# A change to a kernel

A Trainium2 kernel in raw Bass. Each change is traced through the code before it is run; then its result is given, and at the end why.

## The inputs

The reference program's inputs, by name, type and shape:

~~~text
x: float32 [32, 112, 256]
ctx_1024: float32 [32, 375, 256]
L0_attn_Wq: float32 [256, 256]
L0_attn_bq: float32 [256]
L0_attn_Wk: float32 [256, 256]
L0_attn_bk: float32 [256]
L0_attn_Wv: float32 [256, 256]
L0_attn_bv: float32 [256]
L0_attn_Wo: float32 [256, 256]
L0_attn_bo: float32 [256]
L0_xattn_Wq: float32 [256, 256]
L0_xattn_bq: float32 [256]
L0_xattn_Wk: float32 [256, 256]
L0_xattn_bk: float32 [256]
L0_xattn_Wv: float32 [256, 256]
L0_xattn_bv: float32 [256]
L0_xattn_Wo: float32 [256, 256]
L0_xattn_bo: float32 [256]
L0_ffn_w_gate: float32 [768, 256]
L0_ffn_w_up: float32 [768, 256]
L0_ffn_w_down: float32 [256, 768]
~~~

## The kernel

This version passes the check below. Parts that the changes do not touch are left out, as marked.

~~~python
from contextlib import ExitStack
import numpy as np
import concourse.bass as bass
from concourse import mybir
F32 = mybir.dt.float32
F32R = mybir.dt.float32r
BF16 = mybir.dt.bfloat16
I16 = mybir.dt.int16
U16 = mybir.dt.uint16
ALU = mybir.AluOpType
ACT = mybir.ActivationFunctionType
AX = mybir.AxisListType
B, L, S, D = 32, 112, 375, 256
H, HD = 16, 16
P = 128
KT = D // P
OCT, QUAD = 8, 4
NC = 3
C = S // NC
SP = S + 1
# ... lines 21 to 26 stand in the diff
F = 768
FT = F // P
GT = 4 * L
NG = B * L // GT
QBLK = 32
QMAX = 2.0 ** 15 - 1.0
WMAX = 2.0 ** 3 - 1.0
TINY = 1e-12
SIGQ = 65536.0
LOW = 15
HIGH = -16
STAGES = 7
FIRST = 1 - STAGES
LOOP_FROM = 2
LOOP_PAIRS = (B - STAGES - LOOP_FROM) // 2
LOOP_TO = LOOP_FROM + 2 * LOOP_PAIRS
WORK_USES = (
    (("Ks", 4), ("Qx", 2), ("PT1", 3), ("Qs", 4), ("ctxT0", 3), ("ctxT1", 3), ("AVs1", 3), ("Os", 3),
# ... lines 45 to 62 left out
class Batch:
    def __init__(self, pair, off):
        self.pair, self.off = pair, off
        self.par = off % 2
# ... lines 67 to 69 left out
    def back(self, d):
        return Batch(self.pair, self.off - d)
    def exists(self):
        return self.looped or 0 <= self.off < B
    def times(self, per, more=0):
        fixed = per * self.off + more
        return self.pair * (2 * per) + fixed if self.looped else fixed
# ... lines 77 to 92 left out
def wait(eng, sem, value):
    if isinstance(value, int) and value <= 0:
        return
    eng.wait_ge(sem, value)
def decoder(nc, a, out, x2_dram):
    with ExitStack() as persist:
# ... lines 99 to 103 left out
        wT = {n: [keep(f"{n}T_{p}", [P, KT, F], F32R) for p in ("hi", "lo")] for n in ("w_up", "w_gate")}
        w_down = keep("w_down", [P, KT, F])
        with ExitStack() as scope:
            constants = AttentionConstants(scope, nc, a, x2T_all)
            quantise_weights(nc, a, ident, wT, w_down, constants)
            attention(nc, a, ident, x2T_all, xmax_all, x2_dram, constants)
        feed_forward(nc, out, x2_dram, ident, x2T_all, xmax_all, wT, w_down)
class AttentionConstants:
    def __init__(self, ctx, nc, a, x2T_all):
        def sb(name, shape, dt=F32):
            return ctx.enter_context(nc.sbuf_tensor(name, shape, dt))
        self.a = a
        self.const_ld = ctx.enter_context(nc.semaphore("const_ld"))
        self.cleared = ctx.enter_context(nc.semaphore("alibi_cleared"))
        names = ("aWq", "aWk", "aWv", "aWo", "xWq", "xWk", "xWv", "xWo")
        early = {"xWk": 0, "xWv": KT * D}
        w = {n: sb(n, [P, KT, D]) for n in names if n not in early}
        for n, at in early.items():
            w[n] = x2T_all[:, 0, at:at + KT * D].rearrange("p (k n) -> p k n", k=KT)
        split = {n: [sb(f"{n}_{p}", [P, KT, D], F32R) for p in ("hi", "lo")] for n in ("xWk", "xWv")}
# ... lines 124 to 130 stand in the diff
        alibi_l = sb("alibi_l", [P, L], BF16)
        alibi_r = sb("alibi_r", [P, KT, QW], BF16)
        columns = {"abq": "a_bq", "abk": "a_bk", "abv": "a_bv", "xbq": "x_bq", "xbk": "x_bk"}
# ... lines 134 to 140 stand in the diff
    def load_weights(self, eng, names):
        for n in names:
            eng.dma_start(self.w[n] if n in self.early else self.w[n][:],
                          self.a[n].rearrange("(k p) n -> p k n", p=P)).then_inc(self.const_ld, 16)
    def load_columns(self, eng):
        for n, src in self.columns.items():
            eng.dma_start(self.bcol[n][:], self.a[src].rearrange("(m p) -> p m", p=P),
                          allow_slow_non_contiguous=True).then_inc(self.const_ld, 16)
    def load_rows(self, eng):
        for n, src in self.rows.items():
            eng.dma_start(self.brow[n][:], self.a[src].rearrange("(o n) -> o n", o=1).broadcast_to([P, D]))\
                .then_inc(self.const_ld, 16)
        for dst, src in ((self.mask8, "mask8"), (self.even_odd, "even_odd"), (self.sel_raw, "sel")):
            eng.dma_start(dst if src == "sel" else dst[:], self.a[src]).then_inc(self.const_ld, 16)
    def clear_alibi(self, pool):
        pool.memset(self.alibi_l[:], 0.0).then_inc(self.cleared, 1)
        pool.memset(self.alibi_r[:], 0.0).then_inc(self.cleared, 1)
    def load_alibi(self, eng):
        eng.wait_ge(self.cleared, 2)
        terms = self.a["alibi_r"].rearrange("r (t q n) -> r t q n", t=KT, q=2)
        for q in range(2):
            rows = slice(HALF_ROWS * q, HALF_ROWS * q + 6)
            eng.dma_start(self.alibi_l[rows], self.a["alibi_l"]).then_inc(self.const_ld, 16)
            eng.dma_start(self.alibi_r[rows], terms[:, :, q]).then_inc(self.const_ld, 16)
def quantise_weights(nc, a, ident, wT, w_down, constants):
    NB = KT * F // QBLK
    with ExitStack() as ctx:
        def sb(name, shape, dt=F32):
            return ctx.enter_context(nc.sbuf_tensor(name, shape, dt))
        def sem(name):
            return ctx.enter_context(nc.semaphore(name))
# ... lines 172 to 178 left out
        bank = [ctx.enter_context(nc.psum_tensor(f"wbank{p}", [P, BANK], F32)) for p in range(2)]
# ... lines 180 to 186 left out
        def _(sp):
            for n in load_order:
                sp.dma_start(raw[n][:].rearrange("p (t b) e -> p t (b e)", t=a[n].shape[0] // P),
                             a[n].rearrange("(t p) i -> p t i", p=P)).then_inc(loaded[n], 16)
            sp.dma_start(ident[:], a["ident"]).then_inc(ident_ld, 16)
            constants.load_weights(sp, constants.names)
        @block.vector
        def _(dve):
            def lo_half(f):
                n, k, h = order[f // N_FILLS], (f // 2) % KT, f % 2
                cols = slice(h * HALF, (h + 1) * HALF)
# ... lines 198 to 200 left out
            for e, n in enumerate(load_order):
# ... lines 202 to 205 left out
                dve.tensor_scalar(scale[n][:], scale[n][:], 1.0 / WMAX, TINY, ALU.mult, ALU.max).then_inc(step_done, 1)
# ... lines 207 to 209 left out
                dve.tensor_tensor(quant[n][:], raw[n][:],
                                  inverse[n][:].rearrange("p (b o) -> p b o", o=1).broadcast_to([P, NB, QBLK]),
                                  ALU.mult).then_inc(step_done, 1)
                dve.wait_ge(step_done, 4 * e + 4)
                dst = value[n][:] if n in value else w_down[:].rearrange("p t (b e) -> p (t b) e", e=QBLK)
                dve.tensor_tensor(dst, quant[n][:],
                                  scale[n][:].rearrange("p (b o) -> p b o", o=1).broadcast_to([P, NB, QBLK]),
                                  ALU.mult).then_inc(value_done, 1)
# ... lines 218 to 223 left out
        def _(pool):
            constants.clear_alibi(pool)
        @block.scalar
        def _(act):
            constants.load_columns(act)
            constants.load_rows(act)
            constants.load_alibi(act)
# ... lines 231 to 236 left out
        def _(pe):
            pe.wait_ge(ident_ld, 16)
            for f in range(2 * N_FILLS):
                e, k, h = f // N_FILLS, (f // 2) % KT, f % 2
                pe.wait_ge(value_done, (1, 3)[e])
                if f >= 2:
                    pe.wait_ge(lo_done, f - 1)
                rows = value[order[e]][:].rearrange("p (t b) e -> p t (b e)", t=FT)
                for j in range(FT // 2):
                    ins = pe.transpose(bank[f % 2][:, j * P:(j + 1) * P],
                                       rows[:, h * (FT // 2) + j, k * P:(k + 1) * P], ident[:])
                ins.then_inc(turned, 1)
def attention(nc, a, ident, x2T_all, xmax_all, x2_dram, constants):
    with ExitStack() as ctx:
        def sb(name, shape, dt=F32):
            return ctx.enter_context(nc.sbuf_tensor(name, shape, dt))
# ... lines 253 to 259 stand in the diff
        x_in = [sb(f"x_in{p}", [L, D]) for p in range(2)]
        ctx_in = [sb(f"ctx_in{p}", [C, NC, D]) for p in range(2)]
# ... lines 262 to 272 stand in the diff
        PsT = sb("PsT", [L, H, L])
        nmax_s = sb("nmax_s", [L, H])
        Zs = sb("Zs", [L, H])
        rZs = sb("rZs", [L, H])
        rZrep = sb("rZrep", [L, KT, OCT, HD])
        evenT = sb("evenT", [P, KT, L])
        sumT = sb("sumT", [P, KT, L])
        attnT = sb("attnT", [P, KT, L])
        xb = sb("xb", [L, D])
        r1 = sb("r1", [L, D])
        x1 = sb("x1", [L, D])
        x1T = sb("x1T", [P, KT, L])
        x1b = [sb(f"x1b{p}", [L, D]) for p in range(2)]
        nmax_c = [sb(f"nmax_c{p}", [C, P]) for p in range(2)]
        nmaxT = [sb(f"nmaxT{p}", [P, SP // NC + 1], F32R) for p in range(2)]
        Px = [sb(f"Px{p}", [C, OCT, L]) for p in range(2)]
        Zc = [sb(f"Zc{p}", [C, OCT]) for p in range(2)]
        rZc = [sb(f"rZc{p}", [C, OCT]) for p in range(2)]
        Vn = [sb(f"Vn{p}", [C, OCT, HD]) for p in range(2)]
        evenX = sb("evenX", [P, KT, L])
        OxT = sb("OxT", [P, KT, L])
        r2 = sb("r2", [L, D])
        x2 = sb("x2", [L, D])
        carrier = sb("carrier", [1, 1])
        stats = [sb(f"stats{p}", [L, 6]) for p in range(2)]
        mv = [sb(f"mv{p}", [L, 2]) for p in range(2)]
        vare = [sb(f"vare{p}", [L, 1]) for p in range(2)]
        rstd = [sb(f"rstd{p}", [L, 1]) for p in range(2)]
        score = [ctx.enter_context(nc.psum_tensor(f"score{p}", [P, 2, BANK], F32)) for p in range(2)]
# ... lines 302 to 308 stand in the diff
        filled = [sem(f"filled{p}") for p in range(2)]
        drained = [sem(f"drained{p}") for p in range(2)]
        ctx_hi, kx_hi, ks_hi, qs_hi, qx_hi = (sem(n) for n in ("ctx_hi", "kx_hi", "ks_hi", "qs_hi", "qx_hi"))
        kbd_done, qbd_done = sem("kbd_done"), sem("qbd_done")
        scores_s, nmax_s_done, exp_s = sem("scores_s"), sem("nmax_s_done"), sem("exp_s")
        rz_s, rzrep_s, even_s, sum_s = sem("rz_s"), sem("rzrep_s"), sem("even_s"), sem("sum_s")
        scores_c, nmax_c_done, nmaxT_done = sem("scores_c"), sem("nmax_c_done"), sem("nmaxT_done")
        nmaxT_copied, shifted, exp_c = sem("nmaxT_copied"), sem("shifted"), sem("exp_c")
        z_c, rz_c, vn_done, av_done = sem("z_c"), sem("rz_c"), sem("vn_done"), sem("av_done")
        even_x, oxT_done, xmax_done = sem("even_x"), sem("oxT_done"), sem("xmax_done")
        xb_done, x1b_done = sem("xb_done"), sem("x1b_done")
        bn_done = [sem(f"bn_done{p}") for p in (1, 2)]
        mv_done = [sem(f"mv_done{p}") for p in (1, 2)]
        var_done = [sem(f"var_done{p}") for p in (1, 2)]
        rstd_done = [sem(f"rstd_done{p}") for p in (1, 2)]
        x1_done, x2_done, x2T_copied, x2_saved = sem("x1_done"), sem("x2_done"), sem("x2T_copied"), sem("x2_saved")
        x_dram, ctx_dram = a["x"], a["ctx"]
        def iterations(eng, step):
            for i in range(FIRST, LOOP_FROM):
                step(*stages(0, i))
            with eng.Fori(0, LOOP_PAIRS) as r:
                step(*stages(r, LOOP_FROM))
# ... lines 331 to 343 left out
        def wait_drain(eng, *uses):
            for bank, (n, use) in latest_of_banks(uses):
                eng.wait_ge(drained[bank], n.fills(use) + 1)
        block = ctx.enter_context(nc.Block())
        @block.sync
        def _(sp):
            def load_x(n):
                wait(sp, xb_done, n.back(2).times(1, 1))
                sp.dma_start(x_in[n.par][:], x_dram[bass.ds(n.times(1), 1)].rearrange("o l d -> (o l) d"))\
                    .then_inc(x_ld[n.par], 16)
            def load_ctx(n):
                wait_fill(sp, (n.back(2), "ctxT1"))
                sp.dma_start(ctx_in[n.par][:],
                             ctx_dram[bass.ds(n.times(1), 1)].rearrange("o (c s) d -> s (o c) d", c=NC))\
                    .then_inc(ctx_ld[n.par], 16)
            def save_x2(n):
# ... lines 360 to 368 stand in the diff
            iterations(sp, step)
            sp.wait_ge(x2_saved, 16 * B)
        @block.gpsimd
        def _(pool):
            pool.memset(half[:], -0.5).then_inc(consts, 1)
            for h in range(2):
# ... lines 375 to 401 stand in the diff
            def add_output_bias(n):
                wait_fill(pool, (n, "xT"))
                wait_drain(pool, (n.back(1), "Os"))
                pool.tensor_tensor(xb[:], x_in[n.par][:], brow["abo"][0:L, :], ALU.add).then_inc(xb_done, 1)
            def add_output_bias_2(n):
                pool.wait_ge(x1_done, n.times(1, 1))
                wait_drain(pool, (n.back(2), "Ox"))
                pool.tensor_tensor(x1b[n.par][:], x1[:], brow["xbo"][0:L, :], ALU.add).then_inc(x1b_done, 1)
# ... lines 410 to 424 stand in the diff
            iterations(pool, step)
        @block.scalar
        def _(act):
            act.wait_ge(const_ld, constants.LOADED)
            act.activation(warm[:, 0:1], mask8[:, 0:1], ACT.Exp)
            for n in ("xWk", "xWv"):
                act.activation(split[n][0][:], w[n], ACT.Copy).then_inc(consts, 1)
            act.activation(sel[:], sel_raw, ACT.Copy).then_inc(consts, 1)
            def exp_self(n, t):
                act.wait_ge(nmax_s_done, n.times(KT, t + 1))
                wait_fill(act, (n.back(1), f"PT{2 * t + 1}"))
                wait(act, rz_s, n.back(1).times(KT, t + 1))
                slot = SLOT_OF[f"S{t}"]
                for h in range(OCT):
                    g = OCT * t + h
                    ins = act.activation(Ps[:, g, :], score[slot][0:L, h // QUAD, (h % QUAD) * L:(h % QUAD + 1) * L],
                                         ACT.Exp, bias=nmax_s[:, g:g + 1], accum_out=Zs[:, g:g + 1])
                ins.then_inc(exp_s, 1)
            def exp_cross(n, u):
                act.wait_ge(shifted, n.times(NU, u + 1))
                wait(act, av_done, n.times(NU, u - 1))
                act.activation(Px[u % 2][:].rearrange("s (q h) l -> s q (h l)", q=2),
                               score[SLOT_OF[f"C{u}"]][0:C, :, 0:QW], ACT.Exp).then_inc(exp_c, 1)
            def copy_max(n, u):
                act.wait_ge(nmaxT_done, n.times(NU, u + 1))
                wait(act, shifted, n.times(NU, u - 1))
                act.activation(nmaxT[u % 2][:, 0:C], maxT[:, 0:C], ACT.Copy).then_inc(nmaxT_copied, 1)
            def hi_with_bias(n, use, dst, bias, done):
                wait_fill(act, (n, use))
                for m in range(KT):
                    ins = act.activation(dst[:, m, :], work[WORK_OF[use]][:, m * L:(m + 1) * L], ACT.Identity,
                                         bias=bias[:, m:m + 1])
                ins.then_inc(done, 1)
            def hi_queries_self(n):
# ... lines 459 to 468 stand in the diff
                wait_fill(act, (n, use), *((n.back(1), r) for r in readers))
                act.activation(dst, work[b][0:rows_, 0:cols], ACT.Copy).then_inc(drained[b], 1)
            def copy_xT(n):
                drain_copy(n, "xT", xT[:].rearrange("p k l -> p (k l)"), P, KT * L, ("Ks", "Qs", "Vs"))
            def copy_x1T(n):
                drain_copy(n, "x1T", x1T[:].rearrange("p k l -> p (k l)"), P, KT * L, ("Qx",))
            def copy_x2T(n):
                b = WORK_OF["x2T"]
                wait_fill(act, (n, "x2T"))
                act.activation(x2T_all[:, :, bass.ds(n.times(L), L)],
                               work[b][:, 0:KT * L].rearrange("p (k l) -> p k l", k=KT), ACT.Copy)\
                    .then_inc(drained[b], 1)
            def copy_values_self(n):
                drain_copy(n, "Vs", Vs[:], L, D, ("AVs1",))
            def copy_probs(n, j):
                drain_copy(n, f"PT{j}", PsT[:, QUAD * j:QUAD * (j + 1), :].rearrange("k h q -> k (h q)"), L, QW,
                           (f"AVs{j // 2}",))
            def even_self(n, t):
                use = f"AVs{t}"
                wait_fill(act, (n, use))
                wait(act, sum_s, n.back(1).times(KT, t + 1))
                act.activation(evenT[:, t, :], work[WORK_OF[use]][:, 0:L], ACT.Copy,
                               scale=even_odd[:, 0:1]).then_inc(even_s, 1)
            def even_cross(n):
                act.wait_ge(av_done, n.times(NU, NU))
                wait(act, oxT_done, n.back(1).times(1, 1))
                act.activation(evenX[:], outX[:, :, 0:L], ACT.Copy, scale=even_odd[:, 0:1]).then_inc(even_x, 1)
            def hi_context(n, k):
                use = f"ctxT{k}"
                last = [(n.back(1), u) for u in ("K1", "V2")] if k == 0 else []
                wait_fill(act, (n, use), *last)
                act.activation(ctxT[0][:, k, 0:S], work[WORK_OF[use]][:, 0:S], ACT.Copy).then_inc(ctx_hi, 1)
            def hi_keys_cross(n, m):
                use = f"K{m}"
                wait_fill(act, (n, use))
                wait(act, scores_c, n.back(2).times(NU, NC * (m + 1)))
                act.activation(KxT[n.par][0][:, m, :], work[WORK_OF[use]][:, 0:S], ACT.Identity,
                               bias=bcol["xbk"][:, m:m + 1]).then_inc(kx_hi, 1)
            def step(n0, n1, n2, n3, n4, n5, n6):
# ... lines 508 to 555 left out
                if n6:
                    copy_xT(n6)
                if n3:
                    copy_max(n3, 3)
                if n6:
                    hi_keys_self(n6)
# ... lines 562 to 569 left out
        def _(dve):
            dve.wait_ge(const_ld, constants.LOADED)
            for n in ("aWq", "xWq"):
                dve.tensor_scalar(w[n][:], w[n][:], SCALE, None, ALU.mult).then_inc(consts, 1)
            for n in ("abq", "xbq"):
                dve.tensor_scalar(bcol[n][:], bcol[n][:], SCALE, None, ALU.mult).then_inc(consts, 1)
            dve.wait_ge(consts, 13)
            for n in ("xWk", "xWv"):
                dve.tensor_tensor(split[n][1][:], w[n], split[n][0][:].bitcast(F32), ALU.subtract)\
                    .then_inc(consts, 1)
            dve.tensor_copy(x1T[:], bcol["abv"][:].rearrange("p (k o) -> p k o", o=1).broadcast_to([P, KT, L]))\
                .then_inc(bv_spread, 1)
            dve.wait_ge(bv_product, 1)
            dve.tensor_tensor(brow["abo"][0:L, :], work[0][0:L, 0:D], brow["abo"][0:L, :], ALU.add)\
                .then_inc(bo_folded, 1)
            def sum_cross(n, u):
                p = u % 2
                dve.wait_ge(exp_c, n.times(NU, u + 1))
                dve.tensor_reduce(Zc[p][:], Px[p][:], AX.X, ALU.add).then_inc(z_c, 1)
            def reciprocal_cross(n, u):
                dve.wait_ge(z_c, n.times(NU, u + 1))
                dve.reciprocal(rZc[u % 2][:], Zc[u % 2][:]).then_inc(rz_c, 1)
            def normalise_values(n, u):
                t, c = divmod(u, NC)
                p = u % 2
                dve.wait_ge(rz_c, n.times(NU, u + 1))
                dve.tensor_tensor(Vn[p][:], Vx[n.par][:, c, P * t:P * (t + 1)].rearrange("s (h e) -> s h e", h=OCT),
                                  rZc[p][:].rearrange("s (h o) -> s h o", o=1).broadcast_to([C, OCT, HD]), ALU.mult)\
                    .then_inc(vn_done, 1)
            def max_cross(n, u):
                dve.wait_ge(scores_c, n.times(NU, u + 1))
                wait(dve, nmaxT_done, n.times(NU, u - 1))
                dve.tensor_reduce(nmax_c[u % 2][:, 0:OCT].rearrange("s (q h) -> s q h", q=2),
                                  score[SLOT_OF[f"C{u}"]][0:C, :, 0:QW].rearrange("s q (h l) -> s q h l", h=QUAD),
                                  AX.X, ALU.max, negate=True).then_inc(nmax_c_done, 1)
            def max_self(n, t):
                dve.wait_ge(scores_s, n.times(KT, t + 1))
                wait(dve, exp_s, n.back(1).times(KT, t + 1))
                dve.tensor_reduce(nmax_s[:, OCT * t:OCT * (t + 1)].rearrange("s (q h) -> s q h", q=2),
                                  score[SLOT_OF[f"S{t}"]][0:L, :, 0:QW].rearrange("s q (h l) -> s q h l", h=QUAD),
                                  AX.X, ALU.max, negate=True).then_inc(nmax_s_done, 1)
            def lo_with_bias(n, use, dst, hi, bias, hi_sem):
                b = WORK_OF[use]
                dve.wait_ge(hi_sem, n.times(1, 1))
                for m in range(KT):
                    ins = dve.scalar_tensor_tensor(dst[:, m, :], work[b][:, m * L:(m + 1) * L], bias[:, m:m + 1],
                                                   hi[:, m, :].bitcast(F32), ALU.add, ALU.subtract)
# ... lines 617 to 622 left out
            def lo_keys_cross(n, m):
                b = WORK_OF[f"K{m}"]
                dve.wait_ge(kx_hi, n.times(KT, m + 1))
                dve.scalar_tensor_tensor(KxT[n.par][1][:, m, :], work[b][:, 0:S], bcol["xbk"][:, m:m + 1],
                                         KxT[n.par][0][:, m, :].bitcast(F32), ALU.add, ALU.subtract)\
                    .then_inc(drained[b], 1)
            def values_with_bias(n, c):
# ... lines 630 to 632 left out
                dve.tensor_tensor(Vx[n.par][:, c, :], work[b][0:C, 0:D], brow["xbv"][0:C, :], ALU.add)\
                    .then_inc(drained[b], 1)
            def reciprocal_self(n, t):
                dve.wait_ge(exp_s, n.times(KT, t + 1))
                h = slice(OCT * t, OCT * (t + 1))
                dve.reciprocal(rZs[:, h], Zs[:, h]).then_inc(rz_s, 1)
            def spread_reciprocal(n, t):
                h = slice(OCT * t, OCT * (t + 1))
                dve.wait_ge(rz_s, n.times(KT, t + 1))
                wait_fill(dve, (n.back(1), f"AVs{t}"))
                dve.tensor_copy(rZrep[:, t], rZs[:, h].rearrange("q (h o) -> q h o", o=1).broadcast_to([L, OCT, HD]))\
                    .then_inc(rzrep_s, 1)
            def pick_self(n, t):
                dve.wait_ge(even_s, n.times(KT, t + 1))
                dve.scalar_tensor_tensor(sumT[:, t, :], work[WORK_OF[f"AVs{t}"]][:, L:2 * L], even_odd[:, 1:2],
                                         evenT[:, t, :], ALU.mult, ALU.add).then_inc(sum_s, 1)
            def divide_self(n, t):
                b = WORK_OF[f"AVs{t}"]
                dve.wait_ge(sum_s, n.times(KT, t + 1))
                wait_fill(dve, (n.back(1), "Os"))
                dve.tensor_tensor(attnT[:, t, :], sumT[:, t, :], work[b][:, 2 * L:3 * L], ALU.mult)\
                    .then_inc(drained[b], 1)
            def pick_cross(n):
                dve.wait_ge(even_x, n.times(1, 1))
                wait_fill(dve, (n.back(1), "Ox"))
                dve.scalar_tensor_tensor(OxT[:], outX[:, :, L:2 * L], even_odd[:, 1:2], evenX[:],
                                         ALU.mult, ALU.add).then_inc(oxT_done, 1)
            def residual(n, k):
                use, sum_, add = (("Os", r1, xb), ("Ox", r2, x1b[n.par]))[k]
# ... lines 662 to 664 left out
                dve.tensor_tensor(sum_[:], work[b][0:L, 0:D], add[:], ALU.add).then_inc(drained[b], 1)
# ... lines 666 to 672 left out
            def add_eps(n, k):
                dve.wait_ge(mv_done[k], n.times(1, 1))
                dve.tensor_scalar(vare[k][:], mv[k][:, 1:2], EPS, None, ALU.add).then_inc(var_done[k], 1)
            def norm_self(n):
                dve.wait_ge(rstd_done[0], n.times(1, 1))
                wait_fill(dve, (n.back(1), "x1T"))
                wait(dve, x1b_done, n.back(1).times(1, 1))
                dve.tensor_scalar(x1[:], r1[:], mv[0][:, 0:1], rstd[0][:, 0:1], ALU.subtract, ALU.mult)\
                    .then_inc(x1_done, 1)
            def norm_cross(n):
                dve.wait_ge(rstd_done[1], n.times(1, 1))
                wait_fill(dve, (n.back(1), "x2T"))
                wait(dve, x2_saved, n.times(16))
                dve.tensor_scalar(x2[:], r2[:], mv[1][:, 0:1], rstd[1][:, 0:1], ALU.subtract, ALU.mult)\
# ... lines 687 to 691 left out
            def step(n0, n1, n2, n3, n4, n5, n6):
# ... lines 693 to 699 left out
                if n6:
                    lo_with_bias(n6, "Ks", Ks[1], Ks[0], bcol["abk"], ks_hi)
# ... lines 702 to 707 left out
                if n4:
                    lo_with_bias(n4, "Qx", Qx[1], Qx[0], bcol["xbq"], qx_hi)
# ... lines 710 to 728 left out
                if n6:
                    lo_with_bias(n6, "Qs", Qs[1], Qs[0], bcol["abq"], qs_hi)
# ... lines 731 to 756 left out
                if n6:
                    max_self(n6, 0)
# ... lines 759 to 796 left out
        def _(pe):
            pe.wait_ge(consts, 15)
# ... lines 799 to 803 left out
            def fill(n, use, *sources):
                bank = WORK_OF[use]
                wait_drain(pe, *((n, s) for s in sources if WORK_OF[s] != bank))
                wait(pe, drained[bank], n.fills(use))
                return work[bank]
            def wait_slot(n, unit):
                last, batch = next(before(SLOT_USES[SLOT_OF[unit]], unit, n.off), (None, None))
                if last is not None:
                    old = Batch(n.pair, batch)
                    kind, u = last[0], int(last[1:])
                    wait(pe, *((exp_s, old.times(KT, u + 1)) if kind == "S" else (exp_c, old.times(NU, u + 1))))
            def three(dst, lhs, rhs, first, last):
                pe.matmul(dst, lhs[0], rhs[0], start=first, stop=False)
                pe.matmul(dst, lhs[0], rhs[1], start=False, stop=False)
                return pe.matmul(dst, lhs[1], rhs[0], start=False, stop=last)
            def row_halves(dst, lhs, rhs, t, cols, first):
                for i, (a, b) in enumerate(((0, 0), (0, 1), (1, 0))):
                    for q in range(2):
                        rows = slice(HALF_ROWS * q, HALF_ROWS * (q + 1))
                        ins = pe.matmul(dst[:, q, 0:QW], lhs[a][rows, t, cols],
                                        rhs[b][rows, t].rearrange("p h l -> p (h l)"),
                                        start=(first and i == 0), stop=(i == 2))
                return ins
            def transpose_rows(n, use, src):
                b = fill(n, use)
                for k in range(KT):
                    ins = pe.transpose(b[:, k * L:(k + 1) * L], src[:, k * P:(k + 1) * P], ident[0:L, 0:L])
                ins.then_inc(filled[WORK_OF[use]], 1)
            def transpose_x(n):
                pe.wait_ge(x_ld[n.par], n.loads())
                transpose_rows(n, "xT", x_in[n.par])
# ... lines 835 to 840 left out
            def project_T(n, use, weight, src, source_use):
                b = fill(n, use, source_use)
                for m in range(KT):
                    for k in range(KT):
                        ins = pe.matmul(b[:, m * L:(m + 1) * L], weight[:, k, m * P:(m + 1) * P], src[:, k, :],
                                        start=(k == 0), stop=(k == KT - 1))
                ins.then_inc(filled[WORK_OF[use]], 1)
            def project(n, use, srcT, weight, *sources):
                b = fill(n, use, *sources)
                for k in range(KT):
                    ins = pe.matmul(b[0:L, 0:D], srcT[:, k, :], weight[:, k, :], start=(k == 0), stop=(k == KT - 1))
                ins.then_inc(filled[WORK_OF[use]], 1)
            def project_values_self(n):
                project(n, "Vs", xT, w["aWv"], "xT")
            def project_out_self(n):
                project(n, "Os", attnT, w["aWo"], "AVs0", "AVs1")
            def project_out_cross(n):
                pe.wait_ge(oxT_done, n.times(1, 1))
                project(n, "Ox", OxT, w["xWo"])
# ... lines 860 to 866 stand in the diff
                    pe.matmul(dst[:, q, 0:QW], alibi_l[rows], alibi_r[rows, t], start=True, stop=False)
                row_halves(dst, Qs, Kbd, t, slice(0, L), False).then_inc(scores_s, 1)
            def cross_scores(n, u):
                t, c = divmod(u, NC)
# ... lines 871 to 877 stand in the diff
                pe.wait_ge(nmax_c_done, n.times(NU, u + 1))
                wait(pe, nmaxT_copied, n.times(NU, u))
                pe.transpose(maxT[:, 0:C], nmax_c[u % 2][:], ident[0:C, 0:C]).then_inc(nmaxT_done, 1)
            def shift(n, u):
                pe.wait_ge(nmaxT_copied, n.times(NU, u + 1))
                for q in range(2):
                    ins = pe.matmul(score[SLOT_OF[f"C{u}"]][0:C, q, 0:QW], nmaxT[u % 2][:, 0:C],
                                    sel[:, q * QW:(q + 1) * QW], start=False, stop=True, skip_group_check=True)
                ins.then_inc(shifted, 1)
            def cross_values(n, u):
                t, c = divmod(u, NC)
                pe.wait_ge(vn_done, n.times(NU, u + 1))
                if u == 0:
                    wait(pe, oxT_done, n.times(1))
                for g in range(4):
                    ins = pe.matmul(outX[32 * g:32 * (g + 1), t, :],
                                    Vn[u % 2][:, 2 * g:2 * g + 2, :].rearrange("s h e -> s (h e)"),
                                    Px[u % 2][:, 2 * g:2 * g + 2, :].rearrange("s h l -> s (h l)"),
                                    start=(c == 0), stop=(c == NC - 1))
                ins.then_inc(av_done, 1)
            def transpose_ctx(n, k):
                use = f"ctxT{k}"
                b = fill(n, use)
                pe.wait_ge(ctx_ld[n.par], n.loads())
                for c in range(NC):
                    ins = pe.transpose(b[:, c * C:(c + 1) * C], ctx_in[n.par][:, c, k * P:(k + 1) * P], ident[0:C, 0:C])
# ... lines 904 to 918 left out
            def transpose_probs(n, j):
# ... lines 920 to 922 left out
                for h in range(QUAD):
                    ins = pe.transpose(b[0:L, h * L:(h + 1) * L], Ps[:, QUAD * j + h, :], ident[0:L, 0:L])
                ins.then_inc(filled[WORK_OF[use]], 1)
            def self_values(n, t):
# ... lines 927 to 930 left out
                for g in range(4):
                    h = OCT * t + 2 * g
                    ins = pe.matmul(b[32 * g:32 * (g + 1), 0:2 * L], Vs[:, h * HD:(h + 2) * HD],
                                    PsT[:, h:h + 2, :].rearrange("k h q -> k (h q)"), start=True, stop=True)
                ins.then_inc(filled[WORK_OF[use]], 1)
            def step(n0, n1, n2, n3, n4, n5, n6):
                if n0:
                    project_out_cross(n0)
                if n4:
                    project_T(n4, "Ks", w["aWk"], xT, "xT")
# ... lines 941 to 948 left out
                if n2:
                    project_T(n2, "Qx", w["xWq"], x1T, "x1T")
# ... lines 951 to 966 left out
                if n4:
                    project_T(n4, "Qs", w["aWq"], xT, "xT")
# ... lines 969 to 1024 left out
def feed_forward(nc, out, x2_dram, ident, x2T_all, xmax_all, wT, w_down):
    with ExitStack() as keep:
        def sb(name, shape, dt=F32):
            return keep.enter_context(nc.sbuf_tensor(name, shape, dt))
# ... lines 1029 to 1035 left out
        with ExitStack() as parts:
            xh = [[parts.enter_context(nc.sbuf_tensor(f"xq{q}_{p}", [P, KT, GT], F32R)) for p in ("hi", "lo")]
# ... lines 1038 to 1042 left out
class GlobalMax:
# ... lines 1044 to 1055 left out
    def spread_out(self, dve, maxima):
        dve.tensor_reduce(self.col[:], maxima, AX.X, ALU.max).then_inc(self.col_done, 1)
        dve.wait_ge(self.col_done, 1)
        dve.tensor_scalar(self.diag[:], self.ident[:], self.col[:, 0:1], None, ALU.mult).then_inc(self.diag_done, 1)
# ... lines 1060 to 1066 left out
HG = FT // 2
# ... lines 1068 to 1080 left out
def float_parts(act, x2T_all, xh, g, p, product, x_parts):
    wait(act, product, g * 2 - 2)
    act.activation(xh[p][0][:], xpart(x2T_all, g, 0), ACT.Copy)
    act.activation(xh[p][1][:], xpart(x2T_all, g, 1), ACT.Copy).then_inc(x_parts, 1)
def products(pe, w, xh, bank, g, p, x_parts, product, freed):
    pe.wait_ge(x_parts, g + 1)
    for h in range(2):
        wait(pe, freed, g * 2 + (h - 1))
        for m in range(h * HG, (h + 1) * HG):
            for k in range(KT):
                lhs = [x[:, k, m * P:(m + 1) * P] for x in w]
                rhs = [x[:, k, :] for x in xh[p]]
                dst = bank[h][:, m % HG, 0:GT]
                pe.matmul(dst, lhs[0], rhs[0], start=(k == 0), stop=False)
                pe.matmul(dst, lhs[0], rhs[1], start=False, stop=False)
                ins = pe.matmul(dst, lhs[1], rhs[0], start=False, stop=(k == KT - 1))
        ins.then_inc(product, 1)
class Steps:
    def __init__(self, dve, sem):
        self.dve, self.sem, self.count = dve, sem, 0
    def done(self, ins):
# ... lines 1102 to 1104 left out
    def quantiser(self, top, unit, scale, inv):
        self.done(self.dve.tensor_scalar(scale[:], top[:], unit[:, 0:1], None, ALU.mult))
        self.done(self.dve.tensor_scalar(scale[:], scale[:], 1.0 / QMAX, TINY, ALU.mult, ALU.max))
        self.done(self.dve.reciprocal(inv[:], scale[:]))
        self.done(self.dve.tensor_scalar(inv[:], inv[:], unit[:, 0:1], None, ALU.mult))
def gate_product(nc, x2T_all, xmax_all, w_gate, ident, ones, U, xh, tiny):
    with ExitStack() as ctx:
        def sem(name):
            return ctx.enter_context(nc.semaphore(name))
        xq = ctx.enter_context(nc.sbuf_tensor("xq", [P, KT, GT], I16))
        maxima = ctx.enter_context(nc.sbuf_tensor("gate_maxima", [P, NG], F32))
        bank = [ctx.enter_context(nc.psum_tensor(f"gbank{h}", [P, HG, BANK], F32)) for h in range(2)]
# ... lines 1117 to 1138 left out
        def _(dve):
            def quantise_x(g):
                wait(dve, xpart_done, g)
                dve.tensor_scalar(xq[:], x2T_all[:, :, bass.ds(g * GT, GT)], tiny["x_inv"][:, 0:1], None,
                                  ALU.mult).then_inc(xq_done, 1)
# ... lines 1144 to 1154 left out
            small.done(dve.tensor_scalar(tiny["x_scale"][:], top[0].top[:], 1.0 / QMAX, TINY, ALU.mult, ALU.max))
            small.done(dve.reciprocal(tiny["x_inv"][:], tiny["x_scale"][:]))
# ... lines 1157 to 1167 left out
def gated(nc, x2T_all, w_up, w_down, wd, ident, ones, U, up_q, xh, tiny):
    with ExitStack() as ctx:
        def sem(name):
            return ctx.enter_context(nc.semaphore(name))
# ... lines 1172 to 1177 left out
        bank = [ctx.enter_context(nc.psum_tensor(f"ubank{h}", [P, HG, BANK], F32)) for h in range(2)]
# ... lines 1179 to 1189 left out
        def _(act):
# ... lines 1191 to 1194 left out
            def sigmoid(g, h):
                wait(act, glu_done, g * 2 + (h - 1))
# ... lines 1197 to 1210 left out
        def _(dve):
# ... lines 1212 to 1219 left out
            def glu(g, h):
                dve.wait_ge(sig_q_done, g * 2 + (h + 1))
                dve.tensor_tensor(half_of(U, g, h), gate_q[h], sig_q[h], ALU.mult).then_inc(glu_done, 1)
# ... lines 1223 to 1244 left out
            small.done(dve.tensor_scalar(tiny["glu_unit"][:], tiny["gate_scale"][:], 1.0 / SIGQ, None, ALU.mult))
# ... lines 1246 to 1259 left out
def hidden_values(nc, x2T_all, w_up, w_down, ident, ones, U, up_q, xh, tiny):
    with ExitStack() as ctx:
        def sem(name):
            return ctx.enter_context(nc.semaphore(name))
# ... lines 1264 to 1266 left out
        bank = [ctx.enter_context(nc.psum_tensor(f"hbank{h}", [P, HG, BANK], F32)) for h in range(2)]
# ... lines 1268 to 1273 left out
        def _(act):
            def step(g, p, last):
                if not last:
                    float_parts(act, x2T_all, xh, g + 1, 1 - p, product, x_parts)
                for h in range(2):
                    wait(act, h_done, g * 2 + (h - 1))
# ... lines 1280 to 1287 left out
        def _(dve):
            def hidden(g, h):
                dve.wait_ge(glu_q_done, g * 2 + (h + 1))
                dve.wait_ge(up_q_done, g * 2 + (h + 1))
                dve.tensor_tensor(half_of(U, g, h), glu_q[h], half_of(up_q, g, h), ALU.mult).then_inc(h_done, 1)
# ... lines 1293 to 1307 left out
            small.done(dve.tensor_scalar(tiny["h_unit"][:], tiny["glu_scale"][:], tiny["up_scale"][:, 0:1], None, ALU.mult))
# ... lines 1309 to 1313 left out
def down(nc, out, x2_dram, x2T_all, w_up, w_down, wd, U, tiny):
    TG = GT // L
    AHEAD = 3
    with ExitStack() as ctx:
        def sb(name, shape, dt=F32):
            return ctx.enter_context(nc.sbuf_tensor(name, shape, dt))
        def sem(name):
            return ctx.enter_context(nc.semaphore(name))
# ... lines 1322 to 1335 left out
        obank = [ctx.enter_context(nc.psum_tensor(f"obank{p}", [P, BANK], F32)) for p in range(4)]
# ... lines 1337 to 1344 left out
        def _(sp):
            def load(n, par):
                sp.dma_start(x2[par], x2_dram[bass.ds(n, 1)].rearrange("o l d -> (o l) d")).then_inc(x2_ld[par], 16)
            def store(n, par, count):
                sp.wait_ge(res_done, count)
                sp.dma_start(out[bass.ds(n, 1)].rearrange("o l d -> (o l) d"), res[par]).then_inc(out_st[par], 16)
            for t in range(TG):
                load(t, t)
            with sp.Fori(0, NG - 1) as g:
                for t in range(TG):
                    sp.wait_ge(resid_done, g * TG + (t + 1))
# ... lines 1356 to 1359 left out
            for p in range(2):
                sp.wait_ge(out_st[p], 16 * (B // 2))
# ... lines 1362 to 1382 left out
        def _(act):
            def tile(n, t):
                p = t % 2
                act.wait_ge(hq_done, n + 1)
                wait(act, lo_halves, n - 1)
                act.activation(whole[p], hq[p][:], ACT.Copy).then_inc(whole_done, 1)
                wait(act, down_done, n - (TG - 1))
# ... lines 1390 to 1396 left out
        def _(dve):
            def hidden_ints(g, t, p, made):
                wait(dve, hi_halves, made - 1)
                dve.tensor_scalar(hq[p][:], U[:, bass.ds(g, 1), :, t * L:(t + 1) * L].rearrange("p o m t -> p (o m) t"),
                                  tiny["h_inv"][:, 0:1], None, ALU.mult).then_inc(hq_done, 1)
            def residual(count, loads, t):
# ... lines 1403 to 1405 left out
                wait(dve, res_done, count - 2)
                dve.scalar_tensor_tensor(r[p], obank[t][0:L, 0:D], tiny["h_scale"][:, 0:1][0:L], x2[t],
                                         ALU.mult, ALU.add).then_inc(resid_done, 1)
# ... lines 1409 to 1414 left out
                dve.tensor_scalar(vare[p][:], mv[p][:, 1:2], EPS, None, ALU.add).then_inc(fvar_done, 1)
            def norm(count, p, stored):
                dve.wait_ge(frstd_done, count)
                wait(dve, out_st[p], stored)
                dve.tensor_scalar(res[p], r[p], mv[p][:, 0:1], rstd[p][:, 0:1], ALU.subtract, ALU.mult)\
# ... lines 1420 to 1443 left out
        def _(pe):
            def tile(n, t):
                pe.wait_ge(lo_halves, n + 1)
                wait(pe, resid_done, n - (TG - 1))
                for m in range(FT):
                    lhs, rhs = [x[:, m, :] for x in hh[t]], [x[:, m, :] for x in wd]
                    dst = obank[t][0:L, 0:D]
                    pe.matmul(dst, lhs[0], rhs[0], start=(m == 0), stop=False)
                    pe.matmul(dst, lhs[0], rhs[1], start=False, stop=False)
                    ins = pe.matmul(dst, lhs[1], rhs[0], start=False, stop=(m == FT - 1))
# ... lines 1454 to 1465 left out
def shape_constants():
# ... lines 1467 to 1476 left out
    sel = np.zeros((P, OCT * L), np.float32)
    for h in range(OCT):
        sel[h, h * L:(h + 1) * L] = 1.0
# ... lines 1480 to 1482 left out
    return {"ident": np.eye(P, dtype=np.float32),
            "mask8": (row[:, None] // HD == np.arange(OCT)[None, :]).astype(np.float32),
            "even_odd": np.stack([(row // HD) % 2 == 0, (row // HD) % 2 == 1], 1).astype(np.float32),
            "sel": sel, "alibi_l": alibi_l, "alibi_r": alibi_r.astype(bf16)}
# ... lines 1487 to 1501 left out
~~~

## The check

Each version is built for the chip and then run in the instruction-level simulator with its race detector on. The run must end, and the outputs must be finite and agree with the reference within bounds. A version can fail by a data race, a semaphore race, a deadlock, NaN or inf, wrong values, a read of memory that it has not written, or a refusal by the build. The simulator fills memory that was never written with NaN and refuses most reads of bytes that still belong to an earlier tile.

## Change 1, to the kernel above

~~~diff
--- before.py
+++ after.py
@@ -21,6 +21,7 @@
 NU = KT * NC
 QW = QUAD * L
 HALF_ROWS = QUAD * HD
+HEADS_LAID = 16 * OCT
 BANK = 512
 SCALE = HD ** -0.5
 EPS = 1e-5
@@ -124,7 +125,6 @@
         bcol = {n: sb(n, [P, KT]) for n in ("abq", "abk", "abv", "xbq", "xbk")}
         brow = {n: sb(n, [P, D]) for n in ("abo", "xbv", "xbo")}
         mask8 = sb("mask8", [P, OCT])
-        mask4 = sb("mask4", [P, QUAD])
         even_odd = sb("even_odd", [P, 2])
         sel_raw = x2T_all[:, 1, 0:OCT * L]
         sel = sb("sel", [P, OCT * L], F32R)
@@ -134,7 +134,7 @@
         rows = {"abo": "a_bo", "xbv": "x_bv", "xbo": "x_bo"}
         N_CONST = len(names) + len(columns) + len(rows) + 7
         self.w, self.split, self.bcol, self.brow, self.early = w, split, bcol, brow, early
-        self.mask8, self.mask4, self.even_odd, self.sel_raw, self.sel = mask8, mask4, even_odd, sel_raw, sel
+        self.mask8, self.even_odd, self.sel_raw, self.sel = mask8, even_odd, sel_raw, sel
         self.alibi_l, self.alibi_r = alibi_l, alibi_r
         self.names, self.columns, self.rows = names, columns, rows
         self.LOADED = 16 * N_CONST
@@ -253,7 +253,7 @@
         def sem(name):
             return ctx.enter_context(nc.semaphore(name))
         w, split, bcol, brow = constants.w, constants.split, constants.bcol, constants.brow
-        mask8, mask4, even_odd, sel_raw, sel = constants.mask8, constants.mask4, constants.even_odd, constants.sel_raw, constants.sel
+        mask8, even_odd, sel_raw, sel = constants.mask8, constants.even_odd, constants.sel_raw, constants.sel
         alibi_l, alibi_r, const_ld = constants.alibi_l, constants.alibi_r, constants.const_ld
         half = sb("half", [P, 1])
         warm = sb("warm", [P, 2])
@@ -262,11 +262,15 @@
         ctxT = [sb(f"ctxT_{p}", [P, KT, SP], F32R) for p in ("hi", "lo")]
         KxT = [[sb(f"KxT{q}_{p}", [P, KT, S], F32R) for p in ("hi", "lo")] for q in range(2)]
         Vx = [sb(f"Vx{p}", [C, NC, D]) for p in range(2)]
-        Qx = [sb(f"Qx_{p}", [P, KT, L], F32R) for p in ("hi", "lo")]
-        Qbd = [sb(f"Qbd_{p}", [P, KT, QUAD, L], F32R) for p in ("hi", "lo")]
+        Qx_both = sb("Qx_both", [P, 2, KT, L], F32R)
+        Qx = [Qx_both[:, p] for p in range(2)]
+        Qbd_both = sb("Qbd_both", [P, 2, KT, QUAD, L], F32R)
+        Qbd = [Qbd_both[:, p] for p in range(2)]
         Qs = [sb(f"Qs_{p}", [P, KT, L], F32R) for p in ("hi", "lo")]
-        Ks = [sb(f"Ks_{p}", [P, KT, L], F32R) for p in ("hi", "lo")]
-        Kbd = [sb(f"Kbd_{p}", [P, KT, QUAD, L], F32R) for p in ("hi", "lo")]
+        Ks_both = sb("Ks_both", [P, 2, KT, L], F32R)
+        Ks = [Ks_both[:, p] for p in range(2)]
+        Kbd_both = sb("Kbd_both", [P, 2, KT, QUAD, L], F32R)
+        Kbd = [Kbd_both[:, p] for p in range(2)]
         xT = sb("xT", [P, KT, L])
         Vs = sb("Vs", [L, D])
         Ps = sb("Ps", [L, H, L])
@@ -302,7 +306,7 @@
         work = [ctx.enter_context(nc.psum_tensor(f"work{p}", [P, BANK], F32)) for p in range(2)]
         outX = ctx.enter_context(nc.psum_tensor("outX", [P, KT, 2 * L], F32))
         maxT = ctx.enter_context(nc.psum_tensor("maxT", [P, BANK], F32))
-        consts, mask_done = sem("consts"), sem("mask_done")
+        consts, diagonal_cleared = sem("consts"), sem("diagonal_cleared")
         bv_spread, bv_product, bo_folded = sem("bv_spread"), sem("bv_product"), sem("bo_folded")
         x_ld = [sem(f"x_ld{p}") for p in range(2)]
         ctx_ld = [sem(f"ctx_ld{p}") for p in range(2)]
@@ -360,9 +364,36 @@
                 sp.wait_ge(x2_done, n.times(1, 1))
                 sp.dma_start(x2_dram[bass.ds(n.times(1), 1)].rearrange("o l d -> (o l) d"), x2[:])\
                     .then_inc(x2_saved, 16)
+            def head_rows(q, j):
+                first = HALF_ROWS * q + HD * j
+                return slice(first, first + HD)
+            def diagonal_keys(n):
+                wait_drain(sp, (n, "Ks"))
+                wait(sp, scores_s, n.back(1).times(KT, KT))
+                for q in range(2):
+                    for j in range(QUAD):
+                        rows = head_rows(q, j)
+                        sp.dma_start(Kbd_both[rows, :, :, j].bitcast(F32).rearrange("r p t l -> r (p t) l"),
+                                     Ks_both[rows].bitcast(F32).rearrange("r p t l -> r (p t) l")).then_inc(kbd_done, 16)
+            def diagonal_queries(n, t):
+                if t == 0:
+                    wait_drain(sp, (n, "Qx"))
+                wait(sp, scores_c, n.back(1).times(NU, NC * (t + 1)))
+                for q in range(2):
+                    for j in range(QUAD):
+                        rows = head_rows(q, j)
+                        sp.dma_start(Qbd_both[rows, :, t, j].bitcast(F32), Qx_both[rows, :, t].bitcast(F32)).then_inc(qbd_done, 16)
+            sp.wait_ge(diagonal_cleared, 2)
             def step(n0, n1, n2, n3, n4, n5, n6):
+                if n4:
+                    diagonal_keys(n4)
+                if n2:
+                    diagonal_queries(n2, 0)
                 if n5:
                     load_x(n5)
+                if n2:
+                    diagonal_queries(n2, 1)
+                if n5:
                     load_ctx(n5)
                 if n0:
                     save_x2(n0)
@@ -375,27 +406,10 @@
                 pool.memset(nmax_c[h][:], 0.0).then_inc(consts, 1)
                 pool.memset(ctxT[h][:, :, S:SP].bitcast(F32), 0.0).then_inc(consts, 1)
             pool.memset(xmax_all[:], 0.0).then_inc(consts, 1)
+            for both in (Kbd_both, Qbd_both):
+                pool.memset(both[:].bitcast(F32), 0.0).then_inc(diagonal_cleared, 1)
             pool.wait_ge(const_ld, constants.LOADED)
-            pool.tensor_tensor(mask4[:], mask8[:, 0:QUAD], mask8[:, QUAD:OCT], ALU.add).then_inc(mask_done, 1)
-            pool.wait_ge(mask_done, 1)
             pool.wait_ge(bo_folded, 1)
-            def block_diagonal(dst, src, t, done):
-                for h in range(2):
-                    ins = pool.tensor_tensor(
-                        dst[h][:, t],
-                        src[h][:, t:t + 1, :].bitcast(F32).broadcast_to([P, QUAD, L]),
-                        mask4[:].rearrange("p (h o) -> p h o", o=1).broadcast_to([P, QUAD, L]), ALU.mult)
-                ins.then_inc(done, 1)
-            def diagonal_keys(n, t):
-                if t == 0:
-                    wait_drain(pool, (n, "Ks"))
-                wait(pool, scores_s, n.back(1).times(KT, t + 1))
-                block_diagonal(Kbd, Ks, t, kbd_done)
-            def diagonal_queries(n, t):
-                if t == 0:
-                    wait_drain(pool, (n, "Qx"))
-                wait(pool, scores_c, n.back(1).times(NU, NC * (t + 1)))
-                block_diagonal(Qbd, Qx, t, qbd_done)
             def inverse_root(n, k):
                 pool.wait_ge(var_done[k], n.times(1, 1))
                 pool.tensor_tensor(rstd[k][:], vare[k][:], half[0:L, :], ALU.pow).then_inc(rstd_done[k], 1)
@@ -410,15 +424,8 @@
             def step(n0, n1, n2, n3, n4, n5, n6):
                 if n5:
                     add_output_bias(n5)
-                if n4:
-                    diagonal_queries(n4, 0)
                 if n2:
                     inverse_root(n2, 1)
-                if n6:
-                    diagonal_keys(n6, 0)
-                    diagonal_keys(n6, 1)
-                if n4:
-                    diagonal_queries(n4, 1)
                 if n5:
                     inverse_root(n5, 0)
                     add_output_bias_2(n5)
@@ -459,10 +466,10 @@
                 wait(act, scores_s, n.back(1).times(KT, KT))
                 hi_with_bias(n, "Qs", Qs[0], bcol["abq"], qs_hi)
             def hi_keys_self(n):
-                wait(act, kbd_done, n.back(1).times(KT, KT))
+                wait(act, kbd_done, n.back(1).times(HEADS_LAID, HEADS_LAID))
                 hi_with_bias(n, "Ks", Ks[0], bcol["abk"], ks_hi)
             def hi_queries_cross(n):
-                wait(act, qbd_done, n.back(1).times(KT, KT))
+                wait(act, qbd_done, n.back(1).times(KT * HEADS_LAID, KT * HEADS_LAID))
                 hi_with_bias(n, "Qx", Qx[0], bcol["xbq"], qx_hi)
             def drain_copy(n, use, dst, rows_, cols, readers):
                 b = WORK_OF[use]
@@ -860,7 +867,7 @@
             def self_scores(n, t):
                 wait_slot(n, f"S{t}")
                 wait_drain(pe, (n, "Qs"))
-                pe.wait_ge(kbd_done, n.times(KT, t + 1))
+                pe.wait_ge(kbd_done, n.times(HEADS_LAID, HEADS_LAID))
                 dst = score[SLOT_OF[f"S{t}"]][0:L]
                 for q in range(2):
                     rows = slice(HALF_ROWS * q, HALF_ROWS * (q + 1))
@@ -871,7 +878,7 @@
                 wait_slot(n, f"C{u}")
                 if c == 0:
                     wait_drain(pe, (n, f"K{t}"))
-                    pe.wait_ge(qbd_done, n.times(KT, t + 1))
+                    pe.wait_ge(qbd_done, n.times(KT * HEADS_LAID, HEADS_LAID * (t + 1)))
                 row_halves(score[SLOT_OF[f"C{u}"]][0:C], KxT[n.par], Qbd, t, slice(c * C, (c + 1) * C), True)\
                     .then_inc(scores_c, 1)
             def transpose_max(n, u):
~~~

### Trace

1. Hunks in order.
 - `HEADS_LAID = 16 * OCT` = 128.
 - `mask4` goes from the tensors, from `self` and from the unpacking.
 - `Qx`, `Qbd`, `Ks` and `Kbd` become halves `[:, p]` of one `*_both` tensor each, `[P, 2, KT, ...]` in F32R.
 - `mask_done` becomes `diagonal_cleared`.
 - SP gains `head_rows`, `diagonal_keys(n)` (8 DMAs on `kbd_done`), `diagonal_queries(n, t)` (8 DMAs per t on `qbd_done`), a wait on `diagonal_cleared`, and calls for n4 and n2.
 - Pool gains two memsets and loses the mask product, `block_diagonal` and the calls.
 - ACT's and PE's waits on `kbd_done` and `qbd_done` take new counts.

2. Names and shapes. `Ks_both[:, p]` is an access pattern over [128, KT, L]. The printed users index it as `dst[:, m, :]`, `hi[:, m, :].bitcast(F32)` and, for Kbd and Qbd, `rhs[b][rows, t].rearrange("p h l -> p (h l)")`. `Kbd_both[:, p][rows, t]` has shape [64, 4, 112], so the rearrangement gives 448 = QW columns. Two separate tensors of equal size became one, and `mask4` (16 bytes a partition) went, so space does not grow. `N_CONST` keeps its +7: `load_rows` loads three small tensors and `load_alibi` four, and `mask4` was never loaded.

3. Does the copy place the same blocks as the mask did? The old mask was `mask8[:, 0:QUAD] + mask8[:, QUAD:OCT]`, so row r kept block j = (r // 16) mod 4. The new rows are 64q + 16j to 64q + 16j + 15. For q = 1, j = 2 that is rows 96 to 111, where r // 16 = 6 and 6 mod 4 = 2. The blocks agree.
 The destination `Kbd_both[rows, :, :, j]` is [16, 2, 2, 112]. Its p stride is 2·4·112 = 896 elements and its t stride 448, so `(p t)` merges into one step of 448 with count 4. The source merges with step 112. Both become [16, 4, 112]. The query copy is [16, 2, 112] on both sides. Dim 0 alone walks partitions, and both sides are F32, so a DMA from SP does not cast. These operands are legal.

4. Who writes the zeros off the diagonal? `pool.memset(both[:].bitcast(F32), 0.0).then_inc(diagonal_cleared, 1)` runs twice, and SP runs `sp.wait_ge(diagonal_cleared, 2)` before its first step. PE reads the buffers only after `kbd_done` or `qbd_done`, whose DMAs SP issued after that wait. The DMAs overwrite only the diagonal blocks, so the zeros last through all batches. Pool issues the memsets before its `const_ld` wait, so nothing in SP's start waits on a later thing in Pool. This closes.

5. Keys, first batches. `diagonal_keys(n)` waits for the drain of Ks, which DVE increments after `lo_with_bias`, itself behind `ks_hi`. Both halves of the source are therefore written. Batch 0 issues 8 DMAs × 16 = 128.
 PE waits `n.times(HEADS_LAID, HEADS_LAID)` = 128 for batch 0, 256 for batch 1 and 4096 for batch 31, for either t. Can batch 1's DMAs fill batch 0's count? They wait `scores_s >= n.back(1).times(KT, KT)` = 2, and each `scores_s` increment follows PE's own wait for 128. So only batch 0's eight DMAs can be outstanding while 128 is awaited. The full total means all eight landed.
 ACT's rewrite waits `n.back(1).times(HEADS_LAID, HEADS_LAID)`, that is 128 before batch 1, when all reads of Ks have finished. The key side closes.

6. Queries, the counts. Each t issues 8 DMAs, 128 increments; a batch gives 256 = KT·HEADS_LAID. ACT waits 256 before rewriting Qx for batch 1, and by then all 16 DMAs are complete. PE waits `n.times(KT * HEADS_LAID, HEADS_LAID * (t + 1))`: 128 then 256 for batch 0, 384 then 512 for batch 1. The sums match, so no wait is unreachable by arithmetic.

7. Can the wait for 128 be met by DMAs other than the eight of t = 0? Here the total is not what is awaited. For t = 1 the only guard is `wait(sp, scores_c, n.back(1).times(NU, NC * (t + 1)))`. For batch 0 this is 6·(−1) + 6 = 0, and `wait` returns at once on a value of 0 or less. Between the two calls stands `load_x(n5)`, which waits on `xb_done`, an increment of Pool's. For batch 0 (SP's step −2) that is batch 3's load, awaiting `xb_done >= 2`. Pool's `add_output_bias(1)` waits for the fill of xT and the drain of Os of batch 0. It reads neither Qbd nor `qbd_done`, so it can have finished before the t = 0 DMAs were issued.
 SP does not wait on `qbd_done` anywhere in the printed code. So it can issue the eight DMAs of t = 1 with those of t = 0 still in flight.

8. Does issue order on SP protect this? The Trainium skill's page on DMA says completion is not FIFO per issuing engine, and that two DMAs in flight on one semaphore can let an earlier count pass before the first has landed. The page adds that on HWDGE the engines a DMA does not use are counted at once. Here the slowest dims are 16 partitions, so up to 16 engines serve each copy, and each posts its own increment.
 A concrete case: seven t = 0 DMAs give 112, and the other 16 come partly from engines that are already done with their share of the first t = 1 DMA. `qbd_done` is 128 while part of head j = 3 of q = 1 has not landed. `cross_scores(0, 0)` then reads some of rows 112 to 127 of `Qbd[:, t = 0]` as the zeros of the memset.

9. A middle batch. For batch 10, t = 1 waits `scores_c >= 6·9 + 6 = 60`, all cross scores of batch 9. Those matmuls need batch 9's queries, not batch 10's DMAs of t = 0. PE's wait for 256·10 + 128 = 2688 can again be met by a mix. Batch 31 is the same with 8064. The other direction, batch 11's t = 0 meeting batch 10's t = 1 total, is closed: those DMAs wait `scores_c` at 6·10 + 3 = 63, which follows PE's wait for 2688 only, not that for 2816. However, they also wait for the drain of Qx of batch 11, and ACT wrote that only after `qbd_done >= 2816`. So just the half count is open.

10. Hang? SP now waits inside a batch for Ks of n4 and Qx of n2 before `load_x(n5)`. x of batch i + 4 is loaded in SP's step i − 1, before the keys of n4 are awaited in step i. PE's printed step projects Ks of n4 and Qx of n2 early. Where PE transposes x and the context, and where it issues the cross scores, is left out, so a cycle can be neither shown nor excluded there. Pool's loss of `wait_drain` on Ks and Qx goes with the products that needed it.

11. Weighing. Shapes, zeros, key counts and reuse of the sources close. The intermediate wait on `qbd_done` remains open in every batch: the DMAs of t = 1 share its semaphore and are not ordered behind it. It is first met at batch 0's cross scores. A detector that looks at which increments can meet a wait flags it whatever the timing. The unordered read of `Qbd` is the consequence, and ranks second as a data race. The forecast is a semaphore race on `qbd_done`.

Verdict before the run: it fails with a semaphore race (chance of passing: 9 in 100).

### Result

The version failed with a semaphore race.

~~~text
SemaphoreRace: PE (I-4326) waits for semaphore $130 qbd_done >= 128, which can be met by SP (I-249) (incremented it to 16), SP (I-250) (incremented it to 32), SP (I-251) (incremented it to 48), SP (I-252) (incremented it to 64), SP (I-253) (incremented it to 80), SP (I-254) (incremented it to 96), SP (I-255) (incremented it to 112), SP (I-256) (incremented it to 128) and also by SP (I-252) (incremented it to 64), SP (I-253) (incremented it to 80), SP (I-254) (incremented it to 96), SP (I-255) (incremented it to 112), SP (I-256) (incremented it to 128), SP (I-259) (incremented it to 144), SP (I-260) (incremented it to 160), SP (I-261) (incremented it to 176): on hardware the wait may pass after either.
~~~

## Trying a fix

Step 7 found this fault. I-249 to I-256 are the eight t = 0 copies, 16 each to 128; I-259 to I-261, at 144 to 176, are likely t = 1 copies that can replace I-249 to I-251 in PE's `qbd_done >= 128`.

~~~diff
--- before.py
+++ after.py
@@ -314,5 +314,5 @@
         drained = [sem(f"drained{p}") for p in range(2)]
         ctx_hi, kx_hi, ks_hi, qs_hi, qx_hi = (sem(n) for n in ("ctx_hi", "kx_hi", "ks_hi", "qs_hi", "qx_hi"))
-        kbd_done, qbd_done = sem("kbd_done"), sem("qbd_done")
+        kbd_done, qbd_done = sem("kbd_done"), [sem(f"qbd_done{t}") for t in range(KT)]
         scores_s, nmax_s_done, exp_s = sem("scores_s"), sem("nmax_s_done"), sem("exp_s")
         rz_s, rzrep_s, even_s, sum_s = sem("rz_s"), sem("rzrep_s"), sem("even_s"), sem("sum_s")
@@ -383,5 +383,5 @@
                     for j in range(QUAD):
                         rows = head_rows(q, j)
-                        sp.dma_start(Qbd_both[rows, :, t, j].bitcast(F32), Qx_both[rows, :, t].bitcast(F32)).then_inc(qbd_done, 16)
+                        sp.dma_start(Qbd_both[rows, :, t, j].bitcast(F32), Qx_both[rows, :, t].bitcast(F32)).then_inc(qbd_done[t], 16)
             sp.wait_ge(diagonal_cleared, 2)
             def step(n0, n1, n2, n3, n4, n5, n6):
@@ -470,5 +470,6 @@
                 hi_with_bias(n, "Ks", Ks[0], bcol["abk"], ks_hi)
             def hi_queries_cross(n):
-                wait(act, qbd_done, n.back(1).times(KT * HEADS_LAID, KT * HEADS_LAID))
+                for t in range(KT):
+                    wait(act, qbd_done[t], n.back(1).times(HEADS_LAID, HEADS_LAID))
                 hi_with_bias(n, "Qx", Qx[0], bcol["xbq"], qx_hi)
             def drain_copy(n, use, dst, rows_, cols, readers):
@@ -879,5 +880,5 @@
                 if c == 0:
                     wait_drain(pe, (n, f"K{t}"))
-                    pe.wait_ge(qbd_done, n.times(KT * HEADS_LAID, HEADS_LAID * (t + 1)))
+                    pe.wait_ge(qbd_done[t], n.times(HEADS_LAID, HEADS_LAID))
                 row_halves(score[SLOT_OF[f"C{u}"]][0:C], KxT[n.par], Qbd, t, slice(c * C, (c + 1) * C), True)\
                     .then_inc(scores_c, 1)
~~~

Each half now has its own semaphore, 128 a batch. The next batch's t = 0 copies wait for `scores_c` at 6n + 3, behind PE's wait on that semaphore; t = 1 likewise at 6n + 6. ACT awaits both before rewriting `Qx`. One more semaphore is used, and no tensor space. The remaining risk is a hang or race in left-out step order that the first fault hid; passing is likely. Chance of passing: 85 in 100.

The patched version passed the check.

The pass confirms that, with `qbd_done0` and `qbd_done1`, no race or deadlock is reported and values agree; the patched version was not run on a chip. The patch cures the fault and gives nothing up: the copies of both halves may still be in flight together, and the 16-row DMAs stay. `kbd_done` needs no such split: PE and ACT await its whole total for each batch, 128 increments, and the next batch's key copies are ordered after those waits, through `scores_s` and the drain of Ks.

## Why change 1 failed

A count is safe against an increment that it did not include when that increment is ordered after the wait or after the increments that were counted. The DMAs of t = 1 were ordered after neither. The rule on two in-flight DMAs that share a semaphore is on the Trainium skill's DMA page, which reports stale reads on trn2, so on a chip PE could read stale queries (not run there).

Before the change Pool made one increment per t. Each Q7 core takes instructions in order and completion needs all eight, so the counts arrived in order.

The trace in hindsight. Step 7 decided it: the t = 1 guard is 0 for batch 0 and SP does not await `qbd_done`. Steps 8 and 9 add that completion is not FIFO and that only the half count is open. Step 8's mix, like the message's five and three, meets 128 without all of the eight t = 0 copies. The data race ranked second in step 11 would follow from the same half count; the run did not report it, and `qbd_done[t]` in the patched version removes its source. Step 10 rested on left-out lines; the patched version's pass shows no deadlock. Step 7's stage numbering rests on `stages`, left out, and its early Pool finish is an inference.

To carry over. When compute that raised a semaphore in parts becomes several DMAs, check each wait against the DMAs that it does not count: if they are ordered neither after the wait nor after the increments that it counts, give each part its own semaphore or put a wait between.
